# A change to a kernel

A Trainium2 kernel in Tile for eight cores. Each change is traced through the code before it is run; then its result is given, and at the end why.

## The inputs

From the reference program:

~~~python
kernel_name = 'mk_seq_preln_d2_jaxref_r8_88e21c'
~~~

The reference program's inputs, by name, type and shape, before any split over the cores:

~~~text
L0_attn_x: bfloat16 [16, 256, 128]
L0_attn_W1: bfloat16 [128, 128]
L0_attn_b1: bfloat16 [128]
L0_attn_W2: bfloat16 [128, 16]
L0_attn_b2: bfloat16 [16]
L0_attn_W3: bfloat16 [128, 16]
L0_attn_b3: bfloat16 [16]
L0_attn_A: bfloat16 [128, 16]
L0_ffn_Wr: bfloat16 [128, 9]
L0_ffn_Wg: bfloat16 [9, 128, 352]
L0_ffn_Wu: bfloat16 [9, 128, 352]
L0_ffn_Wd: bfloat16 [9, 352, 128]
L1_attn_Wk: bfloat16 [128, 128]
L1_attn_Wq: bfloat16 [128, 128]
L1_attn_Wv: bfloat16 [128, 128]
L1_attn_Wu: bfloat16 [128, 128]
L1_attn_kln_w: bfloat16 [8]
L1_attn_kln_b: bfloat16 [8]
L1_attn_qln_w: bfloat16 [8]
L1_attn_qln_b: bfloat16 [8]
L1_ffn_centroids: bfloat16 [64, 128]
L1_ffn_expert_biases: bfloat16 [64]
L1_ffn_Ws_up: bfloat16 [128, 64]
L1_ffn_Ws_down: bfloat16 [64, 128]
L1_ffn_W_up: bfloat16 [64, 128, 64]
L1_ffn_W_down: bfloat16 [64, 64, 128]
~~~

## The kernel

This version passes the check below. Parts that the changes do not touch are left out, as marked.

~~~python
import contextlib
import numpy as np
import concourse.bass as bass
import concourse.tile as tile
from concourse import mybir
BF = mybir.dt.bfloat16
F32 = mybir.dt.float32
ACT = mybir.ActivationFunctionType
ALU = mybir.AluOpType
AX = mybir.AxisListType
P = 128
H = 128
E0, I0 = 9, 352
NI = E0 * I0
E1, F1 = 64, 64
HEADS, S = 16, 8
EPS = 1e-5
NSEL = (8, 0)
BIAS = {"t": 100, "a0": 47.5, "a1": 40, "r0": 51.5, "s0": 31.7, "r1": 16.7, "s1": 15.7, "f0": 16.9, "su": 4.2, "q0": 20.7, "f1": -7.3, "g1": 10.6, "q1": 24.4, "e0": 12.1, "o0": 29.6, "e1": 25.5, "o1": 27.0, "u0": 19.0, "d0": 16.6, "u1": 14.2, "d1": -12.4}
CFG = {'g1': 14, 'q1': 3, 'r0': 3, 'u0': 0, 'last': 4, 'ev': (), 'pm': (), 'fa': (), 'dx': (4, 0), 'za': (0, 1), 'xa': ()}
SAFE = 75.0
def input_shard_spec():
    return {"L0_attn_x": (("core_a", "core_b", "hbm"), None, None)}
def kernel(tc, ins, outs):
    nc = tc.nc
    out = outs[0]
    with contextlib.ExitStack() as es:
        cp = es.enter_context(tc.tile_pool(name="const", bufs=1))
        rp = es.enter_context(tc.tile_pool(name="ring", bufs=1))
        banks = [es.enter_context(tc.tile_pool(name=f"ps{k}", bufs=1, space=bass.MemoryType.PSUM)) for k in range(8)]
        plan = Plan(nc, tc, cp, banks, {"A": 1, "B": 2, "C": 3, "M": 8, "S": 4}, {"sg": 31, "hd": 6, "cwb": 4})
        plan.rp = rp
        Kern(tc, ins, out, cp, plan).run()
def make_consts():
    p = np.arange(P)
    ident = np.eye(P, dtype=np.float32)
    cm = ident - (p[:, None] // S == p[None, :] // S) / float(S)
    rep = np.zeros((P, P), np.float32)
    rep[:S] = (p[None, :] % S) == np.arange(S)[:, None]
    cen = ident - 1.0 / P
    bf = np.concatenate([ident, cen, cm, rep], 1)
    m4 = ((p[:, None] // S) % 4 == np.arange(4)[None, :]).astype(np.float32)
    f32 = np.concatenate([ident, np.full((P, 64), -0.5, np.float32), m4], 1).astype(np.float32)
    e, j, m = np.arange(P)[:, None, None], np.arange(max(NSEL))[None, :, None], np.arange(P)[None, None, :]
    sel = (e == 2 * j + m // F1).astype(np.float32).reshape(P, -1)
    as_bf = lambda a: (np.ascontiguousarray(a, np.float32).view(np.uint32) >> 16).astype(np.uint16)
    return {"bf": as_bf(bf), "f32": f32, "sel": as_bf(sel)}
def _np_shape(shape, idx):
    if not isinstance(idx, tuple):
        idx = (idx,)
    out, box = [], []
    for d, n in enumerate(shape):
        k = idx[d] if d < len(idx) else slice(None)
        if isinstance(k, slice):
            r = range(*k.indices(n))
            out.append(len(r))
            box.append((r[0], r[-1] + 1))
        else:
            box.append((k, k + 1))
    return tuple(out), tuple(box)
def _rearranged(shape, pattern, sizes):
# ... lines 62 to 75 left out
    size = dict(sizes)
    for g, n in zip(lhs, shape):
        known = int(np.prod([size[a] for a in g if a in size] or [1]))
        for a in g:
            if a not in size:
                size[a] = n // known
    return tuple(int(np.prod([size[a] for a in g])) for g in rhs)
class View:
    def __init__(self, buf, chain, shape, box, dt):
        self.buf, self.chain, self.shape, self.box, self.dt = buf, chain, shape, box, dt
    def _with(self, step, shape, box=None):
        return View(self.buf, self.chain + [step], shape, self.box if box is None else box, self.dt)
    def __getitem__(self, idx):
        shape, box = _np_shape(self.shape, idx)
        return self._with(("__getitem__", (idx,), {}), shape, box if not self.chain else None)
    def rearrange(self, pattern, **kw):
        return self._with(("rearrange", (pattern,), kw), _rearranged(self.shape, pattern, kw))
    def unsqueeze(self, d):
        return self._with(("unsqueeze", (d,), {}), self.shape[:d] + (1,) + self.shape[d:])
    def to_broadcast(self, shape):
        return self._with(("to_broadcast", (shape,), {}), tuple(shape))
    def real(self):
        ap = self.buf.tile
        for m, a, k in self.chain:
            ap = getattr(ap, m)(*a, **k)
        return ap
class Buf:
    def __init__(self, shape, dt, name, space, tile=None):
        self.shape, self.dt, self.name, self.space, self.tile = tuple(shape), dt, name, space, tile
        self.writes, self.reads, self.users, self.ready = [], [], [], 0.0
        self.slot = None
    def __getitem__(self, idx):
        return View(self, [], self.shape, tuple((0, n) for n in self.shape), self.dt)[idx]
class Op:
    __slots__ = ("eng", "obj", "method", "args", "kw", "dur", "succ", "npred", "ready", "rank", "bias", "allocs",
                 "start", "end", "i", "stage", "np0", "rd0", "views", "ins", "cols", "small", "low")
class Engine:
    def __init__(self, plan, eng, obj):
        self._plan, self._eng, self._obj = plan, eng, obj
    def __getattr__(self, method):
        return lambda *a, **k: self._plan.record(self._eng, self._obj, method, a, k)
class Plan:
    HOP = {"PE": 0.2, "ACT": 0.18, "DVE": 0.17, "POOL": 0.15, "SP": 0.0}
    OWN = {"PE": 0.0, "ACT": 0.06, "DVE": 0.06, "POOL": 0.1, "SP": 0.0}
    def __init__(self, nc, tc, cp, banks, caps, rings):
        self.nc, self.tc, self.cp, self.banks, self.caps, self.rings = nc, tc, cp, banks, caps, rings
        self.ops, self.stage, self.arena = [], "a0", None
        self.vector, self.scalar, self.gpsimd = Engine(self, "DVE", nc.vector), Engine(self, "ACT", nc.scalar), Engine(self, "POOL", nc.gpsimd)
        self.tensor, self.sync = Engine(self, "PE", nc.tensor), Engine(self, "SP", nc.sync)
        self.n = 0
    def buf(self, shape, dt, name, space="sb"):
        self.n += 1
        return Buf(shape, dt, f"{name}_{self.n}", space)
    def edge(self, a, b, hop=0.0):
        if a is not b:
            a.succ.append((b, hop))
            b.npred += 1
    def record(self, eng, obj, method, args, kw):
# ... lines 134 to 140 left out
        op.views = w + r
        hit = lambda x, y: all(a < d and c < b for (a, b), (c, d) in zip(x, y))
        preds = {}
        for v in r:
# ... lines 145 to 167 left out
    def cost(self, op, w, r):
        eng, m, kw = op.eng, op.method, op.kw
        free = lambda v: int(np.prod(v.shape[1:]))
        op.cols = 0
        op.small = 0
# ... lines 173 to 198 left out
    def run(self):
# ... lines 200 to 235 left out
        ready = [op for op in ops if op.npred == 0]
        tick, cols, warm, t_small = 0, 0.0, False, None
        order = []
        while ready:
            best = None
            slot_of = {}
            for op in ready:
                t = max(free[op.eng], op.ready)
                ok, sl = True, []
                for b in op.allocs:
                    pool = ring[b.space[5:]] if b.space.startswith("ring:") else bank
                    if pool is bank:
                        held = sum(1 for x in bank if x[1] is not None and x[1].space == b.space)
                        if held >= self.caps[b.space]:
                            ok = False
                            break
                    c = [(x[0], k) for k, x in enumerate(pool) if x[1] is None and k not in [q for p_, q in sl if p_ is pool]]
                    if not c:
                        ok = False
                        break
                    tf, k = min(c)
# ... lines 257 to 286 left out
            end = op.end + (2.4 if eng == "SP" else 0.0)
            for b, (pool, k) in zip(op.allocs, sl):
                pool[k][1] = b
                b.slot = (pool is bank, k)
# ... lines 291 to 306 left out
    def issue(self):
        ET = mybir.EngineType
        with self.tc.manual_schedule(engines={ET.PE, ET.Activation, ET.DVE, ET.Pool}):
            for op in self.order:
                for v in op.views:
                    b = v.buf
                    if b.tile is None:
                        if b.space == "sb" and self.arena:
                            b.tile = self.arena.take(b)
                        elif b.space == "sb":
                            b.tile = self.cp.tile(list(b.shape), b.dt, name=b.name)
                        elif b.slot[0]:
                            b.tile = self.banks[b.slot[1]].tile(list(b.shape), b.dt, name=f"bank{b.slot[1]}")
                        else:
                            b.tile = self.rp.tile(list(b.shape), b.dt, name=f"{b.space[5:]}{b.slot[1]}")
                f = lambda v: v.real() if isinstance(v, View) else v
                op.ins = getattr(op.obj, op.method)(*[f(a) for a in op.args], **{k: f(v) for k, v in op.kw.items()})
class Arena:
    def __init__(self, tiles):
        self.tiles, self.k, self.at = tiles, 0, 0
    def take(self, b):
        n = int(np.prod(b.shape[1:])) * (2 if b.dt == F32 else 1)
        if self.at + n > self.tiles[self.k].shape[1]:
            self.k, self.at = self.k + 1, 0
        ap = self.tiles[self.k][0:b.shape[0], self.at:self.at + n]
        self.at += n + n % 2
        if b.dt == F32:
            ap = ap.bitcast(F32)
        if len(b.shape) > 2:
            names = "abcd"[:len(b.shape) - 1]
            ap = ap.rearrange("p (%s) -> p %s" % (" ".join(names), " ".join(names)), **dict(zip(names, b.shape[1:])))
        return ap
class Pool:
    def __init__(self, plan, space):
        self.plan, self.space = plan, space
    def tile(self, shape, dt, name="t", bufs=None):
        space = "ring:" + name if name in self.plan.rings else self.space
        return self.plan.buf(shape, dt, name, space)
class Kern:
    def __init__(self, tc, ins, out, cp, plan):
        self.tc, self.rnc, self.ins, self.out, self.cp = tc, tc.nc, ins, out, cp
        self.nc = self.plan = plan
        self.wp = Pool(plan, "sb")
        self.psA, self.psB, self.psC, self.psM, self.psS = (Pool(plan, k) for k in "ABCMS")
        self.dma_q, self.dma_t, self.dma_done = 0.72, 1.0, []
    def const(self, shape, dt, name):
        return Buf(shape, dt, name, "sb", self.cp.tile(shape, dt, name=name))
    def dma(self, q, out, src, slow=False):
        (self.rnc.sync if q == "sy" else self.rnc.scalar).dma_start(out=out.real(), in_=src)
        size = int(np.prod(out.shape)) * (4 if out.dt == F32 else 2)
        self.dma_q = max(self.dma_q + 0.36, self.dma_done[-8] + 0.7 if len(self.dma_done) >= 8 else 0.0)
        self.dma_t = max(self.dma_t, self.dma_q) + size / 334e3 * (2 if slow else 1)
        out.buf.ready = self.dma_t + 0.95
        self.dma_done.append(out.buf.ready)
    def load(self, q, shape, src, name, dt=BF, slow=False):
        t = self.const(shape, dt, name)
        self.dma(q, t[:], src, slow)
        return t
    def setup(self):
        nc, ins = self.rnc, self.ins
        sy, sc, ga = "sy", "sc", self.plan.gpsimd
        x = ins["L0_attn_x"]
        consts = make_consts()
        cb = nc.inline_tensor(consts["bf"], name="kc_bf")
        cf = nc.inline_tensor(consts["f32"], name="kc_f32")
        csel = nc.inline_tensor(consts["sel"], name="kc_sel")
        cbt = self.const([P, 256], BF, "cb")
        cbt2 = self.const([P, 256], BF, "cb2")
        cbv = cb[:, :].bitcast(BF)
        wc = (self.const([P, 128], BF, "w1"), self.const([P, 32], BF, "w23"))
        self.wrn = self.const([P, E0], BF, "wrn")
        bb = self.const([P, 128], BF, "b1")
        self.cb2 = self.const([2, 160], BF, "csb")
        b1 = ins["L0_attn_b1"][:].partition_broadcast(P)
        xb = self.const([P, 2, 2, H], BF, "xb")
        self.xb = [xb[:, b] for b in range(2)]
        self.dma("sy", xb[:], x.rearrange("b (p i) d -> p b i d", i=2))
        self.dma("sc", cbt[:], cbv[:, 0:256])
        self.dma("sy", wc[0][:], ins["L0_attn_W1"][:, :])
        self.rnc.scalar.preload_act_table(ACT.Softplus)
        self.dma("sc", bb[:], b1)
        self.dma("sy", wc[1][:, 0:16], ins["L0_attn_W2"][:, :])
        self.dma("sc", wc[1][:, 16:32], ins["L0_attn_W3"][:, :])
        for q, k, c in (("sy", "2", slice(128, 144)), ("sc", "3", slice(144, 160)), ("sy", "1", slice(0, 128))):
            self.dma(q, self.cb2[1:2, c], ins["L0_attn_b" + k][:].unsqueeze(0))
        self.dma("sy", self.wrn[:], ins["L0_ffn_Wr"][:, :])
        cft = self.load(sc, [P, cf.shape[1]], cf[:, :], "cf", F32)
        self.wc, self.bb = wc, bb
        self.idf = cft[:, 0:128]
        msk = cft[:, 192:196]
        self.ident = cbt[:, 0:128]
        self.cen = cbt[:, 128:256]
        cm = cbt2[:, 0:128]
        rep = cbt2[0:8, 128:256]
        self.neghalf = self.const([P, 2], F32, "neghalf")
        ga.memset(self.neghalf[:], -0.5)
        self.neg1 = self.const([P, P], BF, "neg1")
        ga.memset(self.neg1[:], -1.0)
        self.eps = self.const([P, 1], F32, "eps")
        ga.memset(self.eps[:], EPS)
        self.one = self.const([P, 1], F32, "one")
        ga.memset(self.one[:], 1.0)
        self.wg = self.load(sy, [P, E0, I0], ins["L0_ffn_Wg"].rearrange("e h i -> h e i"), "wg")
        self.wu = self.load(sy, [P, E0, I0], ins["L0_ffn_Wu"].rearrange("e h i -> h e i"), "wu")
        wd_src = ins["L0_ffn_Wd"].rearrange("e i h -> i e h")
        self.wd = self.const([P, E0, 3, H], BF, "wd")
        for c in range(3):
            r = min(128, I0 - 128 * c)
            self.dma("sy", self.wd[0:r, :, c, :], wd_src[128 * c:128 * c + r])
        self.dma("sy", cbt2[:], cbv[:, 256:512])
        nat = {}
        for n in ("Wq", "Wk", "Wv", "Wu"):
            nat[n] = self.load(sy, [P, P], ins["L1_attn_" + n][:, :], "nat" + n)
        w8 = self.const([S, 4], BF, "lnwb8")
        for i, n in enumerate(("qln_w", "qln_b", "kln_w", "kln_b")):
            self.dma("sy", w8[:, i:i + 1], ins["L1_attn_" + n][:].unsqueeze(1))
        cent_nat = self.load(sy, [E1, P], ins["L1_ffn_centroids"][:, :], "cent_nat")
        self.ebias = self.const([P, E1], BF, "ebias")
        self.dma("sy", self.ebias[:], ins["L1_ffn_expert_biases"][:].partition_broadcast(P))
        self.sel = self.load(sy, [P, max(NSEL), P], csel[:, :].bitcast(BF).rearrange("e (j m) -> e j m", m=P), "sel")
        self.wsu = self.load(sy, [P, F1], ins["L1_ffn_Ws_up"][:, :], "wsu")
        self.wsd = self.load(sy, [F1, H], ins["L1_ffn_Ws_down"][:, :], "wsd")
        self.wup = self.load(sy, [P, E1, F1], ins["L1_ffn_W_up"].rearrange("e d f -> d e f"), "wup", slow=True)
        self.wdn = self.load(sy, [P, E1 // 2, H], ins["L1_ffn_W_down"].rearrange("(j e) f d -> (e f) j d", e=2), "wdn",
                             slow=True)
        self.lw = self.const([1, 4, S], BF, "lnwb_row")
        for i, n in enumerate(("qln_w", "qln_b", "kln_w", "kln_b")):
            self.dma("sy", self.lw[:, i, :], ins["L1_attn_" + n][:].unsqueeze(0))
        self.nat, self.cm, self.rep, self.w8, self.msk, self.cent_nat = nat, cm, rep, w8, msk, cent_nat
        self.vext = []
        for b in range(2):
            v = self.const([P, 2, HEADS, S + 1], BF, f"vext{b}")
            ga.memset(v[:], 1.0)
            self.vext.append(v)
    def setup2(self):
        nc, nat, cm = self.nc, self.nat, self.cm
        self.wqkv = self.const([P, 384], BF, "wqkv")
        ps = self.psM.tile([P, 512], F32, name="M")
        nc.tensor.matmul(ps[:, 0:128], lhsT=nat["Wq"][:], rhs=cm, start=True, stop=True)
        nc.tensor.matmul(ps[:, 128:256], lhsT=nat["Wk"][:], rhs=cm, start=True, stop=True)
        nc.tensor.matmul(ps[:, 256:384], lhsT=nat["Wv"][:], rhs=self.ident, start=True, stop=True)
        nc.tensor.matmul(ps[:, 384:512], lhsT=nat["Wu"][:], rhs=self.ident, start=True, stop=True)
        nc.scalar.activation(out=self.wqkv[:], in_=ps[:, 0:384], func=ACT.Copy)
        self.wut = self.const([P, 128], BF, "wut")
        nc.scalar.activation(out=self.wut[:], in_=ps[:, 384:512], func=ACT.Copy)
        ps2 = self.psM.tile([P, 512], F32, name="M")
        nc.tensor.matmul(ps2[:, 128:192], lhsT=self.cent_nat[:], rhs=self.ident[0:64, 0:64], start=True, stop=True)
        cT = self.const([P, E1], BF, "centT")
        nc.scalar.activation(out=cT[:], in_=ps2[:, 128:192], func=ACT.Copy)
        nc.tensor.matmul(ps2[:, 0:64], lhsT=self.cen, rhs=cT[:], start=True, stop=True)
        nc.tensor.matmul(ps2[:, 64:68], lhsT=self.rep, rhs=self.w8[:], start=True, stop=True)
        self.cent = self.const([P, E1], F32, "cent")
        nc.scalar.activation(out=self.cent[:], in_=ps2[:, 0:64], func=ACT.Copy)
        self.wbf = self.const([P, 4], F32, "lnwb")
        nc.vector.tensor_copy(self.wbf[:], ps2[:, 64:68])
        self.qwb = self.const([P, 2], F32, "qwb")
        nc.vector.tensor_scalar(out=self.qwb[:], in0=self.wbf[:, 0:2], scalar1=self.wbf[:, 2:3], scalar2=None, op0=ALU.mult)
    def rsqrt(self, ss, shape, scale, ph):
        nc, wp = self.nc, self.wp
        v = wp.tile(shape, F32, name="rq_v")
        y = wp.tile(shape, F32, name="rq_y")
        self.tab(nc.scalar.activation(out=v[:], in_=ss[:], func=ACT.Ln, scale=scale, bias=self.eps[:, 0:1]), ph)
        self.tab(nc.scalar.activation(out=y[:], in_=v[:], func=ACT.Exp, scale=-0.5), ph)
        return y
    def tab(self, op, phase):
        self.phases.setdefault(phase, []).append(op)
    def tables(self):
        prev = []
        for k, ops in sorted(self.phases.items()):
            if k > 1:
                a = self.nc.scalar
                ld = a.preload_act_table_set("natural_log_exp_and_others") if k % 2 else a.preload_act_table(ACT.Silu)
                for op in prev:
                    self.after(ld, op)
                for op in ops:
                    self.after(op, ld)
            prev = ops
    def after(self, a, b):
        if a is not None and b is not None:
            self.plan.edge(b, a)
    def evac(self, on_act, out, in_):
        self.nev = getattr(self, "nev", -1) + 1
        if on_act != (self.nev in CFG["ev"]):
            return self.nc.scalar.activation(out=out, in_=in_, func=ACT.Copy)
        return self.nc.vector.tensor_copy(out, in_)
    def stats(self, xf, behind=None):
        nc, wp = self.nc, self.wp
        st = wp.tile([P, 2, 6], F32, name="st")
        mv = wp.tile([P, 2, 2], F32, name="mv")
# ... lines 496 to 499 left out
        rs = wp.tile([P, 2], F32, name="rs")
        ve = wp.tile([P, 2], F32, name="ve")
        self.mk["ve"] = nc.vector.tensor_scalar(out=ve[:], in0=mv[:, :, 1], scalar1=EPS, scalar2=None, op0=ALU.add)
        nc.gpsimd.tensor_tensor(out=rs[:], in0=ve[:], in1=self.neghalf[:, 0:2], op=ALU.pow)
        self.mk['var'] = ve
        return mv, rs
    def transpose(self, xf, f32, on_act, natural=False, behind=None):
        nc, wp = self.nc, self.wp
        dt = F32 if f32 else BF
        pt = self.psM.tile([P, 2, H], dt, name="M")
        for i in range(2):
            self.mk["T"] = nc.tensor.transpose(pt[:, i, :], xf[:, i, :], self.idf if f32 else self.ident)
            self.after(self.mk["T"], behind)
        xT = wp.tile([H, 2, P], dt, name="xTf" if f32 else "xTb", bufs=2 if f32 else 4)
        o = xT[:].rearrange("h i p -> h (i p)").rearrange("h (p i) -> h i p", i=2) if natural else xT[:]
        self.evac(on_act, o, pt[:])
        return xT
    def normalize(self, xf, mv, rs, behind=None):
        xn = self.wp.tile([P, 2, H], BF, name="xnb")
        self.nn = getattr(self, "nn", -1) + 1
        if self.nn in CFG["xa"]:
            nm = self.wp.tile([P, 2], F32, name="nm")
            nr = self.wp.tile([P, 2], F32, name="nr")
            self.nc.gpsimd.tensor_scalar(out=nm[:], in0=mv[:, :, 0], scalar1=-1.0, scalar2=None, op0=ALU.mult)
            self.nc.gpsimd.tensor_tensor(out=nr[:], in0=nm[:], in1=rs[:], op=ALU.mult)
            for i in range(2):
                self.mk["xn"] = self.nc.scalar.activation(out=xn[:, i, :], in_=xf[:, i, :], func=ACT.Identity,
                                                          scale=rs[:, i:i + 1], bias=nr[:, i:i + 1])
            return xn
        for i in range(2):
            self.mk["xn"] = self.nc.vector.tensor_scalar(
                out=xn[:, i, :], in0=xf[:, i, :], scalar1=mv[:, i, 0:1], scalar2=rs[:, i:i + 1],
                op0=ALU.subtract, op1=ALU.mult)
            self.after(self.mk["xn"], behind)
        return xn
    def setup1(self):
        nc = self.nc
        pw = self.psM.tile([P, 160], F32, name="M")
        for w, c in zip(self.wc, (slice(0, 128), slice(128, 160))):
            nc.tensor.matmul(pw[:, c], lhsT=self.neg1[:], rhs=w[:], start=True, stop=True)
            if c.start == 0:
                self.ncs = self.const([P, 128], F32, "ncs")
                nc.scalar.activation(out=self.ncs[:], in_=pw[:, c], func=ACT.Copy)
            nc.scalar.activation(out=self.cb2[0:1, c], in_=pw[0:1, c], func=ACT.Copy)
    def setup1b(self):
        nc = self.nc
        pw = self.psM.tile([P, E0], F32, name="M")
        nc.tensor.matmul(pw[:], lhsT=self.cen, rhs=self.wrn[:], start=True, stop=True)
        self.wr = self.const([P, E0], F32, "wr")
        nc.scalar.activation(out=self.wr[:], in_=pw[:], func=ACT.Copy)
    def l0_attn_a(self, b):
        x = self.xb[b]
        return self.transpose(x, False, True), self.stats(x), self.mk["var"]
    def l0_attn(self, b, xT, mr, ve):
        nc, wp = self.nc, self.wp
        x = self.xb[b]
        mv, rs = mr
        ms = wp.tile([P, 2, 2], BF, name="ms")
        nc.gpsimd.tensor_copy(ms[:, :, 0], mv[:, :, 0])
        nc.gpsimd.tensor_tensor(out=ms[:, :, 1], in0=ve[:], in1=rs[:], op=ALU.mult)
        pm = self.psM.tile([2, 2, P], BF, name="M")
        for i in range(2):
            nc.tensor.transpose(pm[:, i, :], ms[:, i, :], self.ident)
        mr = wp.tile([2, 2, P], BF, name="mr")
        nc.scalar.activation(out=mr[:], in_=pm[:], func=ACT.Copy)
        dl = wp.tile([P, 2, H], F32, name="dl")
        ps = self.psA.tile([P, 2, 128], F32, name="A")
        for i in range(2):
            nc.tensor.matmul(ps[:, i, :], lhsT=xT[:, i, :], rhs=self.wc[0][:], start=True, stop=not CFG["za"][b])
            if CFG["za"][b]:
                nc.tensor.matmul(ps[:, i, :], lhsT=mr[:, i, :], rhs=self.cb2[:, 0:128], start=False, stop=True)
        if CFG["za"][b]:
            for i in range(2):
                self.tab(nc.scalar.activation(out=dl[:, i], in_=ps[:, i, :], func=ACT.Softplus, scale=rs[:, i:i + 1]), 1)
        else:
            zc = wp.tile([P, 2, 128], F32, name="zc")
            z = wp.tile([P, 2, 128], F32, name="z")
            for i in range(2):
                nc.vector.scalar_tensor_tensor(out=zc[:, i, :], in0=self.ncs[:], scalar=mv[:, i, 0:1], in1=ps[:, i, :],
                                               op0=ALU.mult, op1=ALU.add)
            for i in range(2):
                nc.vector.scalar_tensor_tensor(out=z[:, i, :], in0=zc[:, i, :], scalar=rs[:, i:i + 1], in1=self.bb[:],
                                               op0=ALU.mult, op1=ALU.add)
            for i in range(2):
                self.tab(nc.scalar.activation(out=dl[:, i], in_=z[:, i, :], func=ACT.Softplus), 1)
        r2 = wp.tile([P, 2], F32, name="r2")
        r3 = wp.tile([P, 2], F32, name="r3")
        nc.gpsimd.tensor_tensor(out=r2[:], in0=rs[:], in1=rs[:], op=ALU.mult)
        nc.gpsimd.tensor_tensor(out=r3[:], in0=r2[:], in1=rs[:], op=ALU.mult)
        pb = self.psA.tile([P, 2, 32], F32, name="A")
        for i in range(2):
            nc.tensor.matmul(pb[:, i, :], lhsT=xT[:, i, :], rhs=self.wc[1][:], start=True, stop=False)
            nc.tensor.matmul(pb[:, i, :], lhsT=mr[:, i, :], rhs=self.cb2[:, 128:160], start=False, stop=True)
        bc = wp.tile([P, 2, 32], F32, name="bc")
        nc.scalar.activation(out=bc[:], in_=pb[:], func=ACT.Copy)
        pr = wp.tile([P, 2, 16], F32, name="pr")
        rss = wp.tile([P, 2], F32, name="rss")
        for i in range(2):
            nc.vector.scalar_tensor_tensor(out=pr[:, i, :], in0=bc[:, i, 0:16], scalar=r3[:, i:i + 1], in1=bc[:, i, 16:32],
                                           op0=ALU.mult, op1=ALU.mult, accum_out=rss[:, i:i + 1])
        return mv, rss, dl
    def l0_attn_c(self, b, mv, rss, dl, behind=None):
        nc, wp = self.nc, self.wp
        x = self.xb[b]
        u = wp.tile([P, 2, H], F32, name="u")
        x1 = wp.tile([P, 2, H], F32, name="x1")
        for i in range(2):
            ui = nc.vector.scalar_tensor_tensor(out=u[:, i, :], in0=x[:, i, :], scalar=mv[:, i, 0:1], in1=dl[:, i, :],
# ... lines 608 to 613 left out
    def l0_route(self, b, x1, m=None):
        nc, wp = self.nc, self.wp
# ... lines 616 to 619 left out
        pr = self.psM.tile([P, 2, E0], F32, name="M")
        for i in range(2):
            nc.tensor.matmul(pr[:, i, :], lhsT=xr[:, i, :], rhs=self.wr[:], start=True, stop=True)
        xn = self.normalize(x1, mv, rs, m.get("cw"))
        xT = self.transpose(xn, False, True)
        m2["xn"], m2["T"] = self.mk["xn"], self.mk["T"]
        lg = wp.tile([P, 2, E0], F32, name="lg")
        for i in range(2):
            nc.vector.tensor_scalar(out=lg[:, i, :], in0=pr[:, i, :], scalar1=rs[:, i:i + 1], scalar2=None, op0=ALU.mult)
        m8 = wp.tile([P, 2, 8], F32, name="m8")
        for i in range(2):
            nc.vector.max(out=m8[:, i, :], in_=lg[:, i, :])
        av = wp.tile([P, 2], F32, name="av")
        nc.vector.tensor_reduce(out=av[:], in_=m8[:, :, 0:2], axis=AX.X, op=ALU.add)
        d = wp.tile([P, 2, E0], F32, name="d")
        nc.vector.scalar_tensor_tensor(out=d[:], in0=av[:].unsqueeze(2).to_broadcast([P, 2, E0]), scalar=-0.5,
                                       in1=lg[:], op0=ALU.mult, op1=ALU.add)
        th = wp.tile([P, 2, E0], F32, name="th")
        self.tab(nc.scalar.activation(out=th[:], in_=d[:], func=ACT.Tanh), 2)
        msk = wp.tile([P, 2, E0], F32, name="msk")
        for i in range(2):
            nc.vector.tensor_scalar(out=msk[:, i, :], in0=lg[:, i, :], scalar1=m8[:, i, 1:2], scalar2=0.5,
                                    op0=ALU.is_ge, op1=ALU.mult)
        cw = wp.tile([P, 2, E0], BF, name="cw0")
        m2["cw"] = nc.vector.scalar_tensor_tensor(out=cw[:], in0=th[:], scalar=1.0, in1=msk[:], op0=ALU.add, op1=ALU.mult)
        return (xn, xT, cw), m2
    def l0_scale(self, b, xn, xT, cw):
        nc, wp = self.nc, self.wp
        xs = wp.tile([H, E0, 2, P], BF, name="xs")
        yield xs
        d0 = CFG["dx"][b]
        dg = self.p0[b]
        for e0 in range(d0, E0, 4):
            n = min(4, E0 - e0)
            for i in range(2):
                nc.gpsimd.tensor_tensor(out=dg[:, e0 // 4, 0:n, i, :], in0=self.ident.unsqueeze(1).to_broadcast([P, n, P]),
                                        in1=cw[:, i, e0:e0 + n].unsqueeze(2).to_broadcast([P, n, P]), op=ALU.mult)
        if b == 1:
            yield
        for e0 in range(0, E0, 2):
            n = min(2, E0 - e0)
            pb = (self.psM if b else self.psB).tile([P, 2, 2, P], F32, name="M" if b else "B")
            if e0 >= d0:
                for i in range(2):
                    nc.tensor.matmul(pb[:, 0:n, i, :], lhsT=xn[:, i, :], rhs=dg[:, e0 // 4, e0 % 4:e0 % 4 + n, i, :],
                                     start=True, stop=True)
                nc.scalar.activation(out=xs[:, e0:e0 + n], in_=pb[:, 0:n], func=ACT.Copy)
            else:
                for e in range(n):
                    for i in range(2):
                        nc.tensor.matmul(pb[:, e, i, :], lhsT=cw[:, i, e0 + e:e0 + e + 1].to_broadcast([P, P]),
                                         rhs=self.ident, start=True, stop=True)
                nc.vector.tensor_tensor(out=xs[:, e0:e0 + n], in0=pb[:, 0:n],
                                        in1=xT[:].unsqueeze(1).to_broadcast([H, n, 2, P]), op=ALU.mult)
            yield
    def l0_ffn(self, b, x1, xT, xs, scale=None):
        nc, wp = self.nc, self.wp
        xTf = xT[:].rearrange("h i t -> h (i t)")
        acc = self.psC.tile([P, 2, H], F32, name="C")
# ... lines 679 to 682 left out
        for gi, grp in enumerate(groups):
# ... lines 684 to 686 left out
            pg = self.psA.tile([P, 2, 256], F32, name="A")
            pu = self.psB.tile([P, 2, 256], F32, name="B")
            sg = wp.tile([P, 2, 256], BF, name="sg", bufs=32)
            hd = wp.tile([P, 2, 256], BF, name="hd", bufs=6)
            stage = self.plan.stage
            self.plan.stage = "g1" if b else "f0"
            for k, (e, c, _) in enumerate(grp):
                nc.tensor.matmul(pg[0:r, k, :], lhsT=self.wg[:, e, c * 128:c * 128 + r], rhs=xTf, start=True, stop=True)
            sl = nc.scalar.activation(out=sg[0:r, 0:n, :], in_=pg[0:r, 0:n, :], func=ACT.Silu)
            self.tab(sl, 4 if b and gi >= CFG["g1"] else 2)
            self.plan.stage = stage
            for k, (e, c, _) in enumerate(grp):
                nc.tensor.matmul(pu[0:r, k, :], lhsT=self.wu[:, e, c * 128:c * 128 + r],
                                 rhs=xs[:, e].rearrange("h i t -> h (i t)"), start=True, stop=True)
            if (b, gi) in CFG["fa"]:
                ub = wp.tile([P, 2, 256], BF, name="sg")
                nc.scalar.activation(out=ub[0:r, 0:n, :], in_=pu[0:r, 0:n, :], func=ACT.Copy)
                pu = ub
            nc.vector.tensor_tensor(out=hd[0:r, 0:n, :], in0=pu[0:r, 0:n, :], in1=sg[0:r, 0:n, :], op=ALU.mult)
            for k, (e, c, _) in enumerate(grp):
                for i in range(2):
                    last = grp is groups[-1] and k == n - 1 and i == 1
                    nc.tensor.matmul(acc[:, i, :], lhsT=hd[0:r, k, i * 128:(i + 1) * 128], rhs=self.wd[0:r, e, c, :],
                                     start=first, stop=last)
                    first = False
        x2 = wp.tile([P, 2, H], F32, name="x2")
        nc.vector.tensor_tensor(out=x2[:], in0=x1[:], in1=acc[:], op=ALU.add)
        return x2
    def l1_qk(self, b, x2):
        nc, wp = self.nc, self.wp
        act = b == 0
        xn = self.normalize(x2, *self.stats(x2))
        xT = self.transpose(xn, False, act, natural=True)
        ps = self.psM.tile([P, 2, 256], F32, name="M")
        pv = self.psM.tile([P, 2, 128], F32, name="M")
        for i in range(2):
            nc.tensor.matmul(ps[:, i, :], lhsT=xT[:, i, :], rhs=self.wqkv[:, 0:256], start=True, stop=True)
        for i in range(2):
            nc.tensor.matmul(pv[:, i, :], lhsT=xT[:, i, :], rhs=self.wqkv[:, 256:384], start=True, stop=True)
        vx = self.vext[b]
        self.evac(act, vx[:, :, :, 0:S], pv[:].rearrange("p i (h s) -> p i h s", s=S))
        sq = wp.tile([P, 2, 256], BF, name="sq")
        nc.scalar.activation(out=sq[:], in_=ps[:], func=ACT.Square)
        ss = wp.tile([P, 2, 32], F32, name="ss")
        nc.vector.tensor_reduce(out=ss[:], in_=sq[:].rearrange("p i (h s) -> p i h s", s=S), axis=AX.X, op=ALU.add)
        rs = self.rsqrt(ss, [P, 2, 32], 1.0 / S, CFG["q1"] if b else 3)
        qk = wp.tile([P, 2, 32, S], BF, name="qk")
        nc.vector.tensor_tensor(out=qk[:], in0=ps[:].rearrange("p i (h s) -> p i h s", s=S),
                                in1=rs[:].unsqueeze(3).to_broadcast([P, 2, 32, S]), op=ALU.mult)
        pt = self.psM.tile([P, 2, 2, P], BF, name="M")
        for i in range(2):
            for w in range(2):
                nc.tensor.transpose(pt[:, w, i, :], qk[:, i, w * 16:(w + 1) * 16, :].rearrange("p h s -> p (h s)"),
                                    self.ident)
        kT = wp.tile([P, 2, P], BF, name="kT")
        self.evac(act, kT[:], pt[:, 1])
        qT = wp.tile([P, 2, P], BF, name="qT")
        nc.vector.tensor_scalar(out=qT[:], in0=pt[:, 0], scalar1=self.qwb[:, 0:1], scalar2=self.qwb[:, 1:2],
                                op0=ALU.mult, op1=ALU.add)
        qm = wp.tile([P, 4, 2, P], BF, name="qm")
        for j in range(4):
            nc.vector.tensor_scalar(out=qm[:, j], in0=qT[:], scalar1=self.msk[:, j:j + 1], scalar2=None, op0=ALU.mult)
        return kT, qm
    def safe_flag(self):
        nc, wp = self.nc, self.wp
        pw = wp.tile([1, 2, S], F32, name="g_pw")
        nc.vector.tensor_tensor(out=pw[:], in0=self.lw[:, 0:2, :], in1=self.lw[:, 2:3, :].to_broadcast([1, 2, S]), op=ALU.mult)
        p2 = wp.tile([1, 2, S], F32, name="g_p2")
        nc.vector.tensor_tensor(out=p2[:], in0=pw[:], in1=pw[:], op=ALU.mult)
        nb = wp.tile([1, 2], F32, name="g_nb")
        nc.vector.tensor_reduce(out=nb[:, 0:1], in_=p2[:, 0, :], axis=AX.X, op=ALU.max)
        nc.vector.tensor_reduce(out=nb[:, 1:2], in_=p2[:, 1, :], axis=AX.X, op=ALU.add)
        nc.vector.tensor_scalar(out=nb[:, 0:1], in0=nb[:, 0:1], scalar1=float(S), scalar2=None, op0=ALU.mult)
        half = wp.tile([1, 2], F32, name="g_half")
        nc.gpsimd.memset(half[:], 0.5)
        rt = wp.tile([1, 2], F32, name="g_rt")
        nc.gpsimd.tensor_tensor(out=rt[:], in0=nb[:], in1=half[:], op=ALU.pow)
        bd = wp.tile([1, 1], F32, name="g_bd")
        nc.vector.tensor_tensor(out=bd[:], in0=rt[:, 0:1], in1=rt[:, 1:2], op=ALU.add)
        fl = wp.tile([1, 1], mybir.dt.int32, name="g_fl")
        nc.vector.tensor_scalar(out=fl[:], in0=bd[:], scalar1=SAFE, scalar2=None, op0=ALU.is_lt)
        return fl
    def shifted_scores(self, b, kT, qm, p0, p1):
        nc, wp = self.nc, self.wp
        sc = 1.0 / float(np.sqrt(S))
        for h in range(HEADS):
            g, j = h // 4, h % 4
            r = slice(32 * g, 32 * g + 32)
            for i in range(2):
                n = P * (i + 1)
                ps = self.psM.tile([P, n], F32, name="M")
                nc.tensor.matmul(ps[:], lhsT=qm[r, j, i, :], rhs=kT[r].rearrange("p i t -> p (i t)")[:, 0:n], start=True,
                                 stop=True)
                sx = self.slow[i]
                nc.scalar.activation(out=sx[:], in_=ps[:], func=ACT.Copy, scale=sc)
                nc.gpsimd.affine_select(out=sx[:], in_=sx[:], compare_op=ALU.is_ge, fill=-3.0e38, base=P * i,
                                        pattern=[[-1, n]], channel_multiplier=1)
                m = self.slow[2][:, 2 * h + i:2 * h + i + 1]
                nc.vector.tensor_reduce(out=m, in_=sx[:], axis=AX.X, op=ALU.max)
                nc.vector.tensor_scalar(out=sx[:], in0=sx[:], scalar1=m, scalar2=-200.0, op0=ALU.subtract, op1=ALU.max)
                e = self.slow[3 + i]
                self.tab(nc.scalar.activation(out=e[:], in_=sx[:], func=ACT.Exp), 3)
                pt = self.psM.tile([P, 2, P], BF, name="M")
                for w in range(i + 1):
                    nc.tensor.transpose(pt[:, w, :], e[:, w * P:(w + 1) * P], self.ident)
                nc.vector.tensor_copy(p0[:, g, j, i, :], pt[:, 0, :])
                if i:
                    nc.vector.tensor_copy(p1[:, g, j, :], pt[:, 1, :])
    def shifted(self, x2, qk, p):
# ... lines 796 to 803 left out
        for b in range(2):
            plan = Plan(old.nc, old.tc, old.cp, old.banks, old.caps, old.rings)
            plan.rp, plan.arena, plan.stage = old.rp, Arena([wd, wg]), "u0"
            self.nc = self.plan = plan
            for pool in (self.wp, self.psA, self.psB, self.psC, self.psM, self.psS):
                pool.plan = plan
            for t in (x2[b], *qk[b], *p[b], self.vext[b]):
                t.writes, t.reads, t.users = [], [], []
            for t in vars(self).values():
                if isinstance(t, Buf):
                    t.writes, t.reads, t.users = [], [], []
            for v in (self.ident, self.idf, self.cen, self.msk, self.cm):
                v.buf.writes, v.buf.reads, v.buf.users = [], [], []
            self.phases = {}
# ... lines 818 to 829 left out
    def score_tile(self):
        self.nscore = getattr(self, "nscore", 0) + 1
        pool, name = self.psS, "S"
        return pool.tile([P, 512], F32, name=name)
    def l1_scores(self, b, kT, qm):
        nc, wp = self.nc, self.wp
        sc = 1.0 / float(np.sqrt(S))
        p0 = self.p0[b]
        p1 = wp.tile([P, 4, 4, P], BF, name="p1")
        rows = [slice(32 * g, 32 * g + 32) for g in range(4)]
        for kind in range(3):
            sp = [self.score_tile() for _ in range(4)]
# ... lines 842 to 847 left out
            for g in range(4):
                if kind < 2:
                    o = p0[:, g, 2 * kind:2 * kind + 2]
                    ex = nc.scalar.activation(out=o.rearrange("p j i t -> p (j i t)"), in_=sp[g][:], func=ACT.Exp, scale=sc)
                    o, n = o[:, :, 0, :], 2
                else:
# ... lines 854 to 859 left out
    def l1_out(self, b, x2, p0, p1):
        nc, wp = self.nc, self.wp
        vx = self.vext[b]
        ao = (self.psM if b else self.psC).tile([P, 2, HEADS, S + 1], F32, name="M" if b else "C")
# ... lines 864 to 868 left out
        rc = wp.tile([P, 2, HEADS], F32, name="rc")
        nc.vector.reciprocal(out=rc[:], in_=ao[:, :, :, S])
        an = wp.tile([P, 2, HEADS, S], BF, name="an")
        nc.vector.tensor_tensor(out=an[:], in0=ao[:, :, :, 0:S], in1=rc[:].unsqueeze(3).to_broadcast([P, 2, HEADS, S]),
                                op=ALU.mult)
        pt2 = self.psM.tile([P, 2, P], BF, name="M")
        for i in range(2):
            nc.tensor.transpose(pt2[:, i, :], an[:, i].rearrange("p h s -> p (h s)"), self.ident)
        aT = wp.tile([P, 2, P], BF, name="aT")
        self.evac(False, aT[:], pt2[:])
        po = self.psM.tile([P, 2, H], F32, name="M")
        for i in range(2):
            nc.tensor.matmul(po[:, i, :], lhsT=aT[:].rearrange("h i p -> h (i p)")[:, i::2], rhs=self.wut[:], start=True, stop=True)
        pT = self.psM.tile([H, 2, P], F32, name="M")
# ... lines 883 to 886 left out
        x3 = wp.tile([P, 2, H], F32, name="x3")
        nc.vector.tensor_tensor(out=x3[:], in0=x2[:], in1=po[:], op=ALU.add)
        xr = wp.tile([H, 2, P], F32, name="xTf")
        self.evac(False, xr[:], pT[:])
        return x3, xr
    def l1_route(self, b, x3, xr, ph=None):
        nc, wp = self.nc, self.wp
        ph = ph or (CFG["last"] if b else CFG["r0"])
        mv, rs = self.stats(x3)
        pr = self.psM.tile([P, 2, E1], F32, name="M")
        for i in range(2):
            nc.tensor.matmul(pr[:, i, :], lhsT=xr[:, i, :], rhs=self.cent[:], start=True, stop=True)
        hrs = wp.tile([P, 2], F32, name="hrs")
        nc.gpsimd.tensor_scalar(out=hrs[:], in0=rs[:], scalar1=-1.0 if ph % 2 else 0.5, scalar2=None, op0=ALU.mult)
        th = wp.tile([P, 2, E1], F32, name="th1")
        bi = wp.tile([P, 2, E1], F32, name="bi")
# ... lines 903 to 907 left out
        sg = wp.tile([P, 2, E1], F32, name="sg1")
        if ph % 2:
            l1 = wp.tile([P, 2, E1], F32, name="l1p")
# ... lines 911 to 914 left out
        m8 = wp.tile([P, 2, 8], F32, name="m81")
        wm = wp.tile([P, 2, E1], F32, name="wm")
        ws = wp.tile([P, 2], F32, name="ws")
        cw = wp.tile([P, 2, P], BF, name="cw1")
# ... lines 919 to 927 left out
        pt = self.psM.tile([P, 2, P], BF, name="M")
        for i in range(2):
            nc.tensor.transpose(pt[:, i, :], cw[:, i, :], self.ident)
        cwT = wp.tile([P, 2 * P], BF, name="cwT")
# ... lines 932 to 935 left out
        for j0 in range(NSEL[b], E1 // 2, 8):
            t = wp.tile([P, 8, 2 * P], BF, name="cwb")
# ... lines 938 to 942 left out
    def l1_ffn_up(self, b, xT, ph=None):
        nc, wp = self.nc, self.wp
        xTf = xT[:].rearrange("h i t -> h (i t)")
        p_s = self.psA.tile([P, 2, 256], F32, name="A")
        nc.tensor.matmul(p_s[0:64, 0, :], lhsT=self.wsu[:], rhs=xTf, start=True, stop=True)
        hs = wp.tile([64, 2, P], BF, name="hs")
# ... lines 949 to 951 left out
        for j0 in range(0, E1 // 2, 2):
            pu = self.psA.tile([P, 2, 256], F32, name="A")
# ... lines 954 to 957 left out
            sl = wp.tile([P, 2, 256], BF, name="sg", bufs=32)
# ... lines 959 to 962 left out
    def l1_ffn_down(self, b, x3, hs, sls, cwT, cwb):
        nc, wp = self.nc, self.wp
        acc = self.psC.tile([P, 2, H], F32, name="C")
        for i in range(2):
            nc.tensor.matmul(acc[:, i, :], lhsT=hs[:, i, :], rhs=self.wsd[:], start=(i == 0), stop=False)
        NJ = E1 // 2
        for j0 in range(0, NJ, 2):
            hd = wp.tile([P, 2, 256], BF, name="hd", bufs=6)
            if j0 < NSEL[b]:
                pb = self.psB.tile([P, 2, 256], F32, name="B")
# ... lines 973 to 983 left out
        y = wp.tile([P, 2, H], BF, name="yout")
        nc.vector.tensor_tensor(out=y[:], in0=x3[:], in1=acc[:], op=ALU.add)
        return y
    def gather(self, b, y, parts=1):
        tc, nc = self.tc, self.rnc
        if b not in self.every:
            self.every[b] = self.cp.tile([P, 8, 2 * H], BF, name=f"every{b}")
# ... lines 991 to 1002 left out
    def run(self):
        self.mk, self.phases, self.every = {}, {}, {}
        self.setup()
        self.cwd = [self.rnc.dram_tensor(f"cwd{b}", [E1, 2 * P], BF) for b in range(2)]
        self.p0 = [self.wp.tile([P, 4, 4, 2, P], BF, name="p0") for _ in range(2)]
# ... lines 1008 to 1018 left out
        x1, r0 = [None, None], [None, None]
        x1[0] = self.l0_attn_c(0, *at[0])
        self.plan.stage = "r0"
        r0[0], m = self.l0_route(0, x1[0])
# ... lines 1023 to 1028 left out
        r0[1], _ = self.l0_route(1, x1[1])
# ... lines 1030 to 1078 left out
~~~

## The check

Each version is built for the chip and then run in the instruction-level simulator with its race detector on. The run must end, and the outputs must be finite and agree with the reference within bounds. A version can fail by a data race, a semaphore race, a deadlock, NaN or inf, wrong values, a read of memory that it has not written, or a refusal by the build. The simulator fills memory that was never written with NaN and refuses most reads of bytes that still belong to an earlier tile. Tile gives a tile its slot at its first write; tiles of one tag take their slots in the order in which the code first writes them, while other ready work may be reordered; a deadlock over slots is found when the kernel is built.

## Change 1, to the kernel above

~~~diff
--- before.py
+++ after.py
@@ -376,7 +376,8 @@
         wc = (self.const([P, 128], BF, "w1"), self.const([P, 32], BF, "w23"))
         self.wrn = self.const([P, E0], BF, "wrn")
         bb = self.const([P, 128], BF, "b1")
-        self.cb2 = self.const([2, 160], BF, "csb")
+        self.cb2 = self.const([2, 160], BF, "csb16")
+        self.csb = self.const([2, 160], F32, "csb")
         b1 = ins["L0_attn_b1"][:].partition_broadcast(P)
         xb = self.const([P, 2, 2, H], BF, "xb")
         self.xb = [xb[:, b] for b in range(2)]
@@ -387,10 +388,10 @@
         self.dma("sc", bb[:], b1)
         self.dma("sy", wc[1][:, 0:16], ins["L0_attn_W2"][:, :])
         self.dma("sc", wc[1][:, 16:32], ins["L0_attn_W3"][:, :])
+        cft = self.load(sy, [P, cf.shape[1]], cf[:, :], "cf", F32)
         for q, k, c in (("sy", "2", slice(128, 144)), ("sc", "3", slice(144, 160)), ("sy", "1", slice(0, 128))):
             self.dma(q, self.cb2[1:2, c], ins["L0_attn_b" + k][:].unsqueeze(0))
         self.dma("sy", self.wrn[:], ins["L0_ffn_Wr"][:, :])
-        cft = self.load(sc, [P, cf.shape[1]], cf[:, :], "cf", F32)
         self.wc, self.bb = wc, bb
         self.idf = cft[:, 0:128]
         msk = cft[:, 192:196]
@@ -534,13 +535,14 @@
         return xn
     def setup1(self):
         nc = self.nc
+        nc.gpsimd.tensor_copy(self.csb[:], self.cb2[:])
         pw = self.psM.tile([P, 160], F32, name="M")
         for w, c in zip(self.wc, (slice(0, 128), slice(128, 160))):
             nc.tensor.matmul(pw[:, c], lhsT=self.neg1[:], rhs=w[:], start=True, stop=True)
             if c.start == 0:
                 self.ncs = self.const([P, 128], F32, "ncs")
                 nc.scalar.activation(out=self.ncs[:], in_=pw[:, c], func=ACT.Copy)
-            nc.scalar.activation(out=self.cb2[0:1, c], in_=pw[0:1, c], func=ACT.Copy)
+            nc.scalar.activation(out=self.csb[0:1, c], in_=pw[0:1, c], func=ACT.Copy)
     def setup1b(self):
         nc = self.nc
         pw = self.psM.tile([P, E0], F32, name="M")
@@ -554,20 +556,20 @@
         nc, wp = self.nc, self.wp
         x = self.xb[b]
         mv, rs = mr
-        ms = wp.tile([P, 2, 2], BF, name="ms")
+        ms = wp.tile([P, 2, 2], F32, name="ms")
         nc.gpsimd.tensor_copy(ms[:, :, 0], mv[:, :, 0])
         nc.gpsimd.tensor_tensor(out=ms[:, :, 1], in0=ve[:], in1=rs[:], op=ALU.mult)
-        pm = self.psM.tile([2, 2, P], BF, name="M")
-        for i in range(2):
-            nc.tensor.transpose(pm[:, i, :], ms[:, i, :], self.ident)
-        mr = wp.tile([2, 2, P], BF, name="mr")
+        pm = self.psM.tile([2, 2, P], F32, name="M")
+        for i in range(2):
+            nc.tensor.transpose(pm[:, i, :], ms[:, i, :], self.idf)
+        mr = wp.tile([2, 2, P], F32, name="mr")
         nc.scalar.activation(out=mr[:], in_=pm[:], func=ACT.Copy)
         dl = wp.tile([P, 2, H], F32, name="dl")
         ps = self.psA.tile([P, 2, 128], F32, name="A")
         for i in range(2):
             nc.tensor.matmul(ps[:, i, :], lhsT=xT[:, i, :], rhs=self.wc[0][:], start=True, stop=not CFG["za"][b])
             if CFG["za"][b]:
-                nc.tensor.matmul(ps[:, i, :], lhsT=mr[:, i, :], rhs=self.cb2[:, 0:128], start=False, stop=True)
+                nc.tensor.matmul(ps[:, i, :], lhsT=mr[:, i, :], rhs=self.csb[:, 0:128], start=False, stop=True)
         if CFG["za"][b]:
             for i in range(2):
                 self.tab(nc.scalar.activation(out=dl[:, i], in_=ps[:, i, :], func=ACT.Softplus, scale=rs[:, i:i + 1]), 1)
@@ -589,7 +591,7 @@
         pb = self.psA.tile([P, 2, 32], F32, name="A")
         for i in range(2):
             nc.tensor.matmul(pb[:, i, :], lhsT=xT[:, i, :], rhs=self.wc[1][:], start=True, stop=False)
-            nc.tensor.matmul(pb[:, i, :], lhsT=mr[:, i, :], rhs=self.cb2[:, 128:160], start=False, stop=True)
+            nc.tensor.matmul(pb[:, i, :], lhsT=mr[:, i, :], rhs=self.csb[:, 128:160], start=False, stop=True)
         bc = wp.tile([P, 2, 32], F32, name="bc")
         nc.scalar.activation(out=bc[:], in_=pb[:], func=ACT.Copy)
         pr = wp.tile([P, 2, 16], F32, name="pr")
~~~

### Trace

1. Hunks in order.
 - Setup, allocation: `self.cb2` keeps [2,160] BF under name `csb16`; a new `self.csb` [2,160] F32 named `csb` joins the const pool.
 - Setup, loads: `cft` moves ahead of the three bias-row DMAs, from the `sc` queue to `sy`.
 - `setup1`: a new `nc.gpsimd.tensor_copy(self.csb[:], self.cb2[:])`; the two ACT evacuations of `pw[0:1, c]` now target `csb[0:1, c]` instead of `cb2[0:1, c]`.
 - `l0_attn`: `ms`, `pm`, `mr` become F32; the transposes use `self.idf`; the rank-2 correction matmuls take `rhs=self.csb[...]`, columns 0:128 and 128:160.

2. Allocation. `csb` adds 160*4 = 640 bytes per partition. `ms` goes from 8 to 16 bytes and `mr` from 512 to 1024 bytes, for each b. Growth is under 2 KiB. The total cannot be formed, because arena and other sizes are partly left out. The names `csb16` and `csb` differ, so the two tiles in the const pool do not share a tag. `buf` appends a counter to work tiles, so `ms_N` and `mr_N` stay distinct as well. Nothing follows from this hunk alone.

3. The moved load. Is `cft` still defined before use? `cft = self.load(sy, ...)` precedes `self.idf = cft[:, 0:128]`, and `cf` and `sy` are bound at the top of `setup`. The load writes the whole [P, 196] tile (128 + 64 + 4 columns). All its readers come later in program order and depend on the DMA through Tile. The move and the queue change together alter only timing and the modelled `ready`, with the issue order planned from it. Closed by the `cft = self.load(...)` line itself.

4. The fp32 transposes. `pm` is [2, 2, 128] F32, which is 2*128*4 = 1024 bytes per partition and within one 2 KiB bank. For i=0, `ms[:, 0, :]` is [128, 2] F32 with identity `idf` [128,128] F32, and the output `pm[:, 0, :]` is [2,128] F32. For i=1, the output is the second 512 bytes. The Trainium skill's PSUM page says that a transpose writes the input dtype, so an F32 input goes with an F32 output. Each transpose is complete in itself, so clearing the bank's bits between the two loses no data. The ACT copy to `mr` F32 reads both halves, which both transposes wrote. The POOL lines write both columns of `ms`: `ms[:, :, 0]` from `mv`, and `ms[:, :, 1]` from `ve*rs`. No gap is found here.

5. The accumulating matmuls. For b=0 and b=1, `CFG["za"]` is (0, 1). With b=0, only the `pb` group uses `csb[:, 128:160]`. With b=1, both `ps` and `pb` use it. In `pb`, i=0: a bf16 matmul with `start=True, stop=False`, then an F32 x F32 matmul with `lhsT=mr[:, 0, :]` [2,128], `rhs=csb[:, 128:160]` [2,32], `start=False, stop=True`. Both operands of the second matmul are F32, so dtypes do not mix within an instruction; the PSUM result is F32 in both. For i=1, the new group begins after the first is finished, in other columns of the bank. The start clears bits but not data, and no further accumulation goes onto i=0. The arithmetic of the group is sound if `csb` is right.

6. Who writes the two rows of `csb`? Row 1 comes from `tensor_copy(self.csb[:], self.cb2[:])`. Row 0 first comes from the same copy and is then overwritten by ACT: `csb[0:1, 0:128]` at the first trip of the loop and `csb[0:1, 128:160]` at the second. Together these cover 160 columns. Could ACT run before the copy and be overwritten? Both writes overlap in `csb[0:1]`, and program order has the copy first. Tile tracks write after write and supplies the semaphore between POOL and ACT. The planner's edge code in `record` is partly left out, but its `hit` line compares boxes, and (0,2)x(0,160) overlaps (0,1)x(0,128). The final contents of `csb` are therefore finite, with no race.

7. What does the copy read? `self.cb2[:]` is both partitions, 0 and 1, columns 0:160. Writers of `cb2` after the change:
 - `self.dma(q, self.cb2[1:2, c], ...)` with c = 128:144, 144:160, 0:128. These fill partition 1, columns 0 to 159.
 - Partition 0: the only former writer was `nc.scalar.activation(out=self.cb2[0:1, c], ...)`, and the diff redirects it to `csb`.
 
 Does a memset cover partition 0? The printed `ga.memset` calls in `setup` take `neghalf`, `neg1`, `eps`, `one` and `v` of `vext`; none takes `cb2`. `setup2`, `setup1b` and the rest of `setup1` never name it. Some lines of `run` are left out, but none of the printed parts names such a write. Partition 0 of `csb16` thus has 160 bf16 elements, 320 bytes, that no printed instruction writes before the copy reads them.

8. Does an earlier tile's data make the read defined? `cp` has `bufs=1` and `const` gives each name its own tile, so no earlier occupant wrote those bytes. The check states that unwritten memory is filled with NaN, and that a version can fail by a read of memory that it has not written. The copy itself reads it; that the copied row 0 is later replaced in `csb` by ACT does not undo the read.

9. Is the read conditional on a schedule? No. The copy is recorded unconditionally as the first line of `setup1`, and any order among engines leaves partition 0 of `cb2` without a writer. The DMA dependence on partition 1 is tracked, so row 1 is sound; this concerns only row 0.

10. The copy's legality: GPSIMD, SBUF to SBUF, bf16 to F32, start partition 0. POOL touches no PSUM here. The build has no stated reason to refuse it. Since the cast is not done by DMA, the HWDGE limit on casting does not arise.

11. Weighing. The one fault that stands is the copy of `cb2[0:1, :]`, which nothing printed writes. It is met on every schedule early in the run, before any attention matmul. If the read itself were tolerated, row 0 would be overwritten before the matmuls and the outputs would come out finite, so NaN in the outputs is less likely than a report at the read. The forecast is a stop for reading never-written memory at the new POOL `tensor_copy`, with a small chance of a pass through an unseen write of row 0 or a tolerated dead NaN.

Verdict before the run: it reads memory that it has not written, or goes out of bounds (chance of passing: 13 in 100).

### Result

The version read memory that it had not written, or went out of bounds.

~~~text
concourse.bass_interp.WorkerFailure: Worker process crashed during simulation: 1 (exit code 1), 2 (exit code 1), 3 (exit code 1), 4 (exit code 1), 5 (exit code 1), 6 (exit code 1), 7 (exit code 1), 8 (exit code 1)
Worker 1 raised RuntimeError: Attempt to read data for sbuf tensor csb16_130 (id: 12) accessed memory that's partially uninitialized
(The other workers' errors are in this exception's `raised`, and on stderr.)
~~~

## Trying a fix

Steps 7 to 9 found it: `csb16_130` is `self.cb2`, whose partition 0 has no writer once both ACT evacuations target `csb`. A repair that keeps the full copy must define that row before it; filling it keeps the copy starting at partition 0.

~~~diff
--- before.py
+++ after.py
@@ -536,4 +536,5 @@
     def setup1(self):
         nc = self.nc
+        nc.gpsimd.memset(self.cb2[0:1, :], 0.0)
         nc.gpsimd.tensor_copy(self.csb[:], self.cb2[:])
         pw = self.psM.tile([P, 160], F32, name="M")
~~~

The memset fills partition 0, columns 0 to 159, and the three DMAs fill partition 1, so the copy reads only written bytes. Their rows are disjoint, so the memset, issued after the DMAs, cannot erase the biases. ACT then replaces row 0 of `csb`. The fill adds no space. What remains at risk is a schedule shift, the roughly 2 KiB growth of the change itself, or a second fault in the fp32 matmuls; a pass is likely. Chance of passing: 84 in 100.

The patched version passed the check.

The run confirms that the read of row 0 was the fault and that the changed kernel ends with values in bounds; it was not run on a chip. The memset writes the 160 elements of row 0 that the copy reads. Their value is dead, since ACT overwrites row 0 of `csb`, so the patch only quiets the check and changes no result. The patch gives up only one more Pool instruction, and the rest of the change is kept. The moved `cft` load and the fp32 hunks were run together.

## Why change 1 failed

The deciding rule comes from the check's text: a version can fail by a read of memory that it has not written. The run shows that this holds even where the value read is dead. The message names the tile `csb16_130`, not the row or the instruction; the printed writers and the pass of the memset on row 0 point to that row. Before the change, ACT itself wrote row 0 of `cb2`, and the matmuls were the readers of both rows.

A chip would not be harmed, by the code (not run). The stale row reaches only `csb` row 0, which ACT overwrites before the matmuls use it. Row 1 is copied from its own partition.

The trace in hindsight. Step 7 decided it, by listing the printed writers of `cb2`; steps 8 and 9 ruled out an earlier occupant's data and a lucky schedule. One claim in step 11 is unsupported: "before any attention matmul". For b=0 the `ps` matmuls take `xT` and `self.wc`, not `csb`, so nothing printed holds them behind the copy; the matmuls with `rhs=self.csb[...]` do depend on it. The failure does not turn on this. Recounted: 640 bytes for `csb`, 1024 for `pm`, 196 columns for `cft`, all right. Step 6 rested partly on the left-out `record`, step 7 on the left-out lines of `run`. The first result settles step 7's doubt about a hidden writer and step 11's about a tolerated dead read. The patched version's pass bears out steps 4, 5 and 6, which found no gap in the fp32 transposes, the mixed accumulation group and the overwrite by ACT.

To carry over. When a change moves a tile's only writer of some rows to another buffer and adds a whole-tile copy of the old one, list the writers of every row that copy reads, even rows overwritten afterwards.
